# A change to a kernel

A Trainium2 kernel in Tile. Each change is traced through the code before it is run; then its result is given, and at the end why.

## The inputs

From the reference program:

~~~python
kernel_name = 'mk_sandwich_d1_jaxref_r2_46a774'
_drawn_inputs = setup_inputs
def setup_inputs(seed: int=0):
    np.random.seed(seed)
    _w = jnp.asarray
    def _L0_attn_setup():
        import jax, jax.numpy as jnp
        import numpy as np
        from jax import lax
        B, T, D, H = (4, 2048, 512, 16)
        d = D // H
        key = jax.random.key(seed)
        k0, k1, k2, k3, k4 = jax.random.split(key, 5)
        s = 1.0 / np.sqrt(D)
        x = jax.random.normal(k0, (B, T, D), dtype=jnp.float32)
        Wv = jax.random.normal(k1, (D, D), dtype=jnp.float32) * s
        Wo = jax.random.normal(k2, (D, D), dtype=jnp.float32) * s
        Wg = jax.random.normal(k3, (H, D), dtype=jnp.float32) * s
        Wb = jax.random.normal(k4, (H, D), dtype=jnp.float32) * s
        return {'x': x, 'Wv': Wv, 'Wo': Wo, 'Wg': Wg, 'Wb': Wb}
    _L0_attn_in = _L0_attn_setup()
    def _L0_ffn_setup():
        import jax, jax.numpy as jnp
        import numpy as np
        LN_EPS = 0.001
        EPS = 1e-05
        QB = 128.0
        def ste_round(x):
            return x + jax.lax.stop_gradient(jnp.round(x) - x)
        key = jax.random.key(seed)
        k1, k2 = jax.random.split(key)
        x = jax.random.normal(k1, (4, 4096, 512), dtype=jnp.float32)
        weight = jax.random.normal(k2, (512, 512), dtype=jnp.float32) * 0.02
        ln_gamma = jnp.ones((512,), dtype=jnp.float32)
        ln_beta = jnp.zeros((512,), dtype=jnp.float32)
        return {'x': x, 'weight': weight, 'ln_gamma': ln_gamma, 'ln_beta': ln_beta}
    _L0_ffn_in = _L0_ffn_setup()
    _d = {'L0_attn_x': _L0_attn_in['x'], 'L0_attn_Wv': _L0_attn_in['Wv'], 'L0_attn_Wo': _L0_attn_in['Wo'], 'L0_attn_Wg': _L0_attn_in['Wg'], 'L0_attn_Wb': _L0_attn_in['Wb'], 'L0_ffn_weight': _L0_ffn_in['weight'], 'L0_ffn_ln_gamma': _L0_ffn_in['ln_gamma'], 'L0_ffn_ln_beta': _L0_ffn_in['ln_beta']}
    _x0 = _d['L0_attn_x']
    _d['L0_attn_x'] = jax.random.normal(jax.random.fold_in(jax.random.key(seed), 1), (4, 4096, 512), dtype=_x0.dtype)
    del _x0
    return _d
def setup_inputs(seed=0):
    import zlib
    import numpy as np
    out = dict(_drawn_inputs(seed))
    spreads = {'L0_ffn_ln_gamma': (1.0, 0.2), 'L0_ffn_ln_beta': (0.0, 0.1)}
    factors = {}
    for name, (base, spread) in spreads.items():
        noise = np.random.default_rng([zlib.crc32(name.encode()), seed]).standard_normal(out[name].shape)
        drawn = base * np.exp(spread * noise) if base else spread * noise
        out[name] = jnp.asarray(drawn.astype(out[name].dtype))
    for name, factor in factors.items():
        out[name] = (out[name] * factor).astype(out[name].dtype)
    return out
~~~

## The kernel

This version passes the check below.

~~~python
from contextlib import ExitStack
import concourse.bass as bass
import concourse.tile as tile
from concourse import bass_isa, mybir
from concourse.masks import make_identity
from concourse._compat import with_exitstack
F32 = mybir.dt.float32
AF = mybir.ActivationFunctionType
ALU = mybir.AluOpType
AX = mybir.AxisListType
P = 128
LN_EPS_OUTER = 1e-5
LN_EPS_FFN = 1e-3
EPS = 1e-5
QB = 128.0
ROUND = 12582912.0
@with_exitstack
def kernel_body(
    ctx: ExitStack,
    tc: tile.TileContext,
    x: bass.AP,
    wv: bass.AP,
    wo: bass.AP,
    wg: bass.AP,
    wb: bass.AP,
    wf: bass.AP,
    ln_g: bass.AP,
    ln_b: bass.AP,
    out: bass.AP,
):
    nc = tc.nc
    B, T, D = x.shape
    H = wg.shape[0]
    DH = D // H
    KC = D // P
    NU = T // DH
    HQ = P // DH
    NQ = H // HQ
    assert D == 512 and DH == 32 and HQ == B == 4 and T % (4 * DH) == 0
    const = ctx.enter_context(tc.tile_pool(name="const", bufs=1))
    dram = ctx.enter_context(tc.tile_pool(name="dram", bufs=1, space=bass.MemoryType.DRAM))
    psum = ctx.enter_context(tc.tile_pool(name="psum", bufs=4, space=bass.MemoryType.PSUM))
    x1_d = dram.tile([NU, P, D], F32, name="x1_d")
    xn_d = dram.tile([NU, P, D], F32, name="xn_d")
    h_d = dram.tile([NU, P, D], F32, name="h_d")
    v_d = dram.tile([NU, P, D], F32, name="v_d")
    def bank(name):
        return psum.tile([P, 512], F32, tag="bank", name=name)
    def quad(name):
        return psum.tile([P, 4, 512], F32, tag="quad", name=name, bufs=1)
    ident = const.tile([P, P], F32, name="ident")
    make_identity(nc, ident)
    mhalf = const.tile([P, H], F32, name="mhalf")
    nc.gpsimd.memset(mhalf, -0.5)
    gmax = const.tile([P, NU], F32, name="gmax")
    negm = const.tile([P, NU], F32, name="negm")
    lng = const.tile([P, KC], F32, name="lng")
    lnb = const.tile([P, KC], F32, name="lnb")
    with nc.allow_non_contiguous_dma(reason="two short vectors, once"):
        nc.sync.dma_start(out=lng, in_=ln_g.rearrange("(k p) -> p k", p=P))
        nc.sync.dma_start(out=lnb, in_=ln_b.rearrange("(k p) -> p k", p=P))
    wq = const.tile([P, KC, D], F32, name="wq")
    nc.sync.dma_start(out=wq, in_=wf.rearrange("(k p) u -> p k u", p=P))
    beta = const.tile([P, 1], F32, name="beta")
    eps2 = const.tile([P, 1], F32, name="eps2")
    def bcast(ap, shape, axis):
        return ap.unsqueeze(axis).to_broadcast(shape)
    def quarters(b):
        return slice(b * DH, (b + 1) * DH)
    def power(pool, t, name):
        r = pool.tile([P, 1], F32, tag="rstd", name=f"rstd_{name}")
        nc.gpsimd.tensor_tensor(r, t, mhalf[:, 0:1], ALU.pow)
        return r
    def rstd_of(pool, var, eps, name):
        t = pool.tile([P, 1], F32, tag="vpe", name=f"vpe_{name}")
        nc.gpsimd.tensor_scalar_add(t, var, eps)
        return power(pool, t, name)
    def mean_var(pool, src, name):
        st = pool.tile([P, 6], F32, tag="st", name=f"st_{name}")
        nc.vector.bn_stats(st, src)
        mv = pool.tile([P, 2], F32, tag="mv", name=f"mv_{name}")
        nc.vector.bn_aggr(mv, st)
        return mv
    with ExitStack() as ph1:
        once = ph1.enter_context(tc.tile_pool(name="once", bufs=1))
        mneg = once.tile([P, DH], F32, name="mneg")
        diag = once.tile([P, DH], F32, name="diag")
        nc.gpsimd.memset(mneg, -1.0)
        nc.gpsimd.memset(diag, 1.0)
        for b in range(B):
            s = quarters(b)
            nc.gpsimd.affine_select(
                out=mneg[s, :], in_=mneg[s, :], compare_op=ALU.is_gt, fill=0.0,
                base=0, pattern=[[1, DH]], channel_multiplier=-1,
            )
        wvbT = once.tile([P, KC, D + 2 * H], F32, name="wvbT")
        woT = once.tile([P, KC, D], F32, name="woT")
        with tc.tile_pool(name="raw", bufs=2) as rawp:
            for w, wt, n in ((wv, wvbT, "wv"), (wo, woT, "wo")):
                raw = rawp.tile([P, KC, D], F32, tag="raw", name=f"raw_{n}")
                nc.sync.dma_start(out=raw, in_=w.rearrange("(o p) i -> p o i", p=P))
                for k in range(KC):
                    ps = bank(f"ps_{n}_{k}")
                    for o in range(KC):
                        nc.tensor.transpose(
                            ps[:, o * P : (o + 1) * P], raw[:, o, k * P : (k + 1) * P], ident
                        )
                    nc.scalar.copy(wt[:, k, 0:D], ps)
            for w, wt, n in ((wb, wvbT[:, :, D : D + H], "wb"), (wg, wvbT[:, :, D + H :], "wg")):
                raw = rawp.tile([H, D], F32, tag="raw_s", name=f"raw_{n}")
                nc.sync.dma_start(out=raw, in_=w)
                ps = bank(f"ps_{n}")
                for k in range(KC):
                    nc.tensor.transpose(
                        ps[:, k * H : (k + 1) * H], raw[:, k * P : (k + 1) * P], ident[:H, :H]
                    )
                nc.scalar.copy(wt, ps[:, : KC * H].rearrange("p (k h) -> p k h", k=KC))
        wm = once.tile([P, KC], F32, name="wm")
        nc.vector.tensor_reduce(wm, woT, AX.X, ALU.add)
        nc.vector.tensor_scalar_mul(wm, wm, -1.0 / D)
        nc.vector.tensor_tensor(woT, woT, bcast(wm, [P, KC, D], 2), ALU.add)
        part = once.tile([P, KC], F32, name="part")
        nc.vector.tensor_reduce(part, wq, AX.X, ALU.add, apply_absolute_value=True)
        nc.vector.tensor_reduce(beta, part, AX.X, ALU.add)
        bsum = once.tile([P, 1], F32, name="bsum")
        nc.gpsimd.partition_all_reduce(bsum, beta, P, bass_isa.ReduceOp.add)
        nc.vector.tensor_scalar_mul(beta, bsum, 1.0 / (D * D))
        rbeta = once.tile([P, 1], F32, name="rbeta")
        nc.vector.tensor_scalar_add(rbeta, beta, EPS)
        nc.vector.reciprocal(rbeta, rbeta)
        nc.vector.tensor_scalar(wq, wq, rbeta, ROUND, ALU.mult, ALU.add)
        nc.vector.tensor_scalar(wq, wq, ROUND, 1.0, ALU.subtract, ALU.min)
        nc.vector.tensor_scalar_max(wq, wq, -1.0)
        nc.vector.tensor_reduce(part, wq, AX.X, ALU.add)
        nc.vector.tensor_scalar_mul(part, part, -1.0 / D)
        nc.vector.tensor_tensor(wq, wq, bcast(part, [P, KC, D], 2), ALU.add)
        nc.vector.tensor_tensor(eps2, beta, beta, ALU.mult)
        nc.vector.reciprocal(eps2, eps2)
        nc.vector.tensor_scalar_mul(eps2, eps2, LN_EPS_OUTER)
        S = once.tile([P, B, NQ, P], F32, name="state")
        nc.vector.memset(S, 0.0)
        NBD = 2
        tbds = []
        for i in range(NBD):
            t_ = once.tile([P, H, P], F32, name=f"tbd_{i}")
            nc.gpsimd.memset(t_, 0.0)
            tbds.append(t_)
        wk = ph1.enter_context(tc.tile_pool(name="wk", bufs=2))
        stat = ph1.enter_context(tc.tile_pool(name="stat", bufs=6))
        cx = [{} for _ in range(NU)]
        sizes = [2, 2, 4, 4, 4]
        NP = 4
        sizes += [2 * NP] * ((NU - sum(sizes)) // (2 * NP))
        firsts = [sum(sizes[:g]) for g in range(len(sizes))]
        assert sum(sizes) == NU
        pairs = {}
        by_seq = "p k (b t) -> p k b t"
        by_head = "p (h d) -> p h d"
        half = D // 2
        HH = H // 2
        def load(i):
            xt = wk.tile([P, D], F32, tag="x", name=f"x_{i}", bufs=4)
            cx[i]["x"] = xt
            for b in range(B):
                nc.sync.dma_start(out=xt[quarters(b), :], in_=x[b, i * DH : (i + 1) * DH, :])
        def x_stats(i):
            cx[i]["mv"] = mean_var(stat, cx[i]["x"], f"a{i}")
        def x_norm(i):
            my = cx[i]
            mv = my.pop("mv")
            rs = rstd_of(stat, mv[:, 1:2], LN_EPS_OUTER, f"a{i}")
            nc.gpsimd.tensor_scalar_mul(negm[:, i : i + 1], mv[:, 0:1], -1.0)
            nb = stat.tile([P, 1], F32, tag="nb", name=f"nb_a{i}")
            nc.gpsimd.tensor_tensor(nb, negm[:, i : i + 1], rs, ALU.mult)
            my["rs"], my["nb"] = rs, nb
        def keys(i):
            my = cx[i]
            my["h"] = wk.tile([P, D], F32, tag="h", name=f"h_{i}")
            nc.scalar.activation(my["h"], my.pop("x"), AF.Identity, bias=my["nb"], scale=my["rs"])
            nc.sync.dma_start(out=h_d[i], in_=my["h"])
        def keys_turn(i):
            my = cx[i]
            h = my["h"]
            ps = bank(f"ps_hT_{i}")
            for k in range(KC):
                nc.tensor.transpose(ps[:, k * P : (k + 1) * P], h[:, k * P : (k + 1) * P], ident)
            hT = wk.tile([P, KC, P], F32, tag="hT", name=f"hT_{i}", bufs=3)
            hN = wk.tile([P, KC, P], F32, tag="hN", name=f"hN_{i}", bufs=3)
            my["hT"], my["hN"] = hT, hN
            nc.scalar.copy(hT.rearrange("p k t -> p (k t)"), ps)
            nc.scalar.copy(
                hN.rearrange(by_seq, b=B)[:, :, :, : DH - 1],
                ps.rearrange("p (k b t) -> p k b t", k=KC, b=B)[:, :, :, 1:],
            )
            if i > 0:
                nc.gpsimd.tensor_copy(
                    cx[i - 1]["hN"].rearrange(by_seq, b=B)[:, :, :, DH - 1 :],
                    hT.rearrange(by_seq, b=B)[:, :, :, 0:1],
                )
            if i == NU - 1:
                nc.gpsimd.memset(hN.rearrange(by_seq, b=B)[:, :, :, DH - 1 :], 0.0)
        def key_squares(i):
            my = cx[i]
            my["sq"] = wk.tile([P, D], F32, tag="sq", name=f"sq_{i}", bufs=1)
            nc.scalar.activation(my["sq"], my.pop("h"), AF.Square)
        def key_sums(i):
            my = cx[i]
            my["ss"] = stat.tile([P, H], F32, tag="ss", name=f"ss_{i}")
            nc.vector.tensor_reduce(
                my["ss"], my.pop("sq").rearrange(by_head, h=H), AX.X, ALU.add
            )
        def key_norms(i):
            my = cx[i]
            ss = my.pop("ss")
            nc.gpsimd.tensor_scalar_max(ss, ss, 1e-24)
            rn = stat.tile([P, H], F32, tag="rn", name=f"rn_{i}")
            nc.gpsimd.tensor_tensor(rn, ss, mhalf, ALU.pow)
            nrm = stat.tile([P, H], F32, tag="nrm", name=f"nrm_{i}")
            nc.gpsimd.tensor_tensor(nrm, ss, rn, ALU.mult)
            my["rn"], my["nrm"] = rn, nrm
        def values(i):
            my = cx[i]
            if i == 0:
                ps = bank("ps_g0")
                for k in range(KC):
                    nc.tensor.matmul(
                        ps[:, :H], lhsT=my["hT"][:, k, :], rhs=wvbT[:, k, D + H :],
                        start=(k == 0), stop=(k == KC - 1),
                    )
                my["gate"] = once.tile([P, H], F32, name="g0")
                nc.scalar.activation(my["gate"], ps[:, :H], AF.Sigmoid)
            my["v"] = wk.tile([P, D], F32, tag="v", name=f"v_{i}")
            my["ps_v"] = ps = bank(f"ps_v1_{i}")
            for k in range(KC):
                nc.tensor.matmul(
                    ps[:, : half + 2 * H], lhsT=my["hN"][:, k, :], rhs=wvbT[:, k, half:],
                    start=(k == 0), stop=(k == KC - 1),
                )
            gb = stat.tile([P, 2, H], F32, tag="gb", name=f"gb_{i}")
            nc.scalar.activation(
                gb, ps[:, half : half + 2 * H].rearrange("p (a h) -> p a h", a=2), AF.Sigmoid
            )
            gr = stat.tile([P, H], F32, tag="gr", name=f"gr_{i}", bufs=22)
            first = my["gate"] if i == 0 else cx[i - 1]["gate"]
            nc.sync.dma_start(out=gr[1:, :], in_=gb[: P - 1, 1, :])
            nc.sync.dma_start(
                out=gr[::DH, :], in_=first[(0 if i == 0 else DH - 1) :: DH, :]
            )
            my["beta"], my["gate"], my["gr"] = gb[:, 0, :], gb[:, 1, :], gr
        def values_out(i, lo):
            my = cx[i]
            s = slice(lo, lo + half)
            hs = slice(lo // DH, lo // DH + HH)
            nc.vector.tensor_tensor(
                my["v"][:, s].rearrange(by_head, h=HH),
                my.pop("ps_v")[:, :half].rearrange(by_head, h=HH),
                bcast(my["nrm"][:, hs], [P, HH, DH], 2), ALU.mult,
            )
            if lo == 0:
                nc.sync.dma_start(out=v_d[i], in_=my.pop("v"))
        def values_rest(i):
            my = cx[i]
            my["ps_v"] = ps = bank(f"ps_v0_{i}")
            for k in range(KC):
                nc.tensor.matmul(
                    ps[:, :half], lhsT=my["hN"][:, k, :], rhs=wvbT[:, k, :half],
                    start=(k == 0), stop=(k == KC - 1),
                )
        def writes(i):
            my = cx[i]
            bet = stat.tile([P, H], F32, tag="bet", name=f"bet_{i}", bufs=22)
            nc.gpsimd.tensor_tensor(bet, my["beta"], my["rn"], ALU.mult)
            nc.gpsimd.tensor_tensor(bet, bet, my["rn"], ALU.mult)
            my["bet"] = bet
            mb = wk.tile([P, H, DH], F32, tag="mb", name=f"mb_{i}", bufs=1)
            nc.gpsimd.tensor_tensor(
                mb.rearrange("p (j q) t -> p j q t", j=HQ),
                bcast(bet.rearrange("p (q j) -> p j q", j=HQ), [P, HQ, NQ, DH], 3),
                mneg.unsqueeze(1).unsqueeze(1).to_broadcast([P, HQ, NQ, DH]), ALU.mult,
            )
            my["mb"] = mb
        def gates(i):
            gr = cx[i]["gr"]
            nc.gpsimd.tensor_tensor(gr, gr, cx[i]["rn"], ALU.mult)
        def grams(i):
            my = cx[i]
            hT = my["hT"]
            my["ps_g"] = ps = quad(f"ps_gram_{i}")
            for q in range(NQ):
                for j in range(HQ):
                    rows = quarters(j)
                    nc.tensor.matmul(
                        ps[:, j, q * P : (q + 1) * P], lhsT=hT[rows, q, :],
                        rhs=hT[rows, q, :], start=True, stop=True,
                    )
        def blocks(i):
            my = cx[i]
            if i % 2 == 0:
                pairs[i // 2] = wk.tile(
                    [P, 2, H, DH], F32, tag="nat", name=f"nat_{i}", bufs=NP + 1
                )
            nat = pairs[i // 2][:, i % 2]
            ps = my.pop("ps_g")
            for b in range(B):
                s = quarters(b)
                nc.scalar.copy(
                    nat[s].rearrange("p (j q) t -> p j q t", j=HQ),
                    ps[s].rearrange("p j (q t) -> p j q t", q=NQ)[:, :, :, s],
                )
            my["nat"] = nat
        def masked(i):
            nat = cx[i].pop("nat")
            nc.gpsimd.tensor_tensor(nat, nat, cx[i].pop("mb"), ALU.mult)
        def invert(g):
            np_ = sizes[g] // 2
            pair = firsts[g] // 2
            na = wk.tile([P, NP, DH, DH], F32, tag="na", name=f"na_{g}", bufs=1)[:, :np_]
            def into(a):
                nc.vector.transpose(na[:, a], pairs.pop(pair + a).rearrange("p u h t -> p t (u h)"))
            def product(s, prs):
                m = DH - 1 - s
                pr = wk.tile([P, NP * (DH // 2) ** 2], F32, tag="pr", name=f"pr_{g}_{s}", bufs=1)
                prs[s] = pr[:, : np_ * m * s].rearrange("p (a t n) -> p a t n", a=np_, n=s)
                nc.vector.tensor_tensor(
                    prs[s], bcast(na[:, :, s + 1 :, s], [P, np_, m, s], 3),
                    bcast(na[:, :, s, :s], [P, np_, m, s], 2), ALU.mult,
                )
            def add(s, prs):
                nc.vector.tensor_tensor(
                    na[:, :, s + 1 :, :s], na[:, :, s + 1 :, :s], prs.pop(s), ALU.add
                )
            def ones():
                nc.vector.tensor_copy(
                    na.rearrange("p a t s -> p a (t s)")[:, :, :: DH + 1],
                    bcast(diag, [P, np_, DH], 1),
                )
            def out(a):
                q = wk.tile([P, 2, H, DH], F32, tag="q", name=f"q_{g}_{a}", bufs=NP + 1)
                nc.vector.transpose(q.rearrange("p u h t -> p t (u h)"), na[:, a])
                for w in range(2):
                    cx[2 * (pair + a) + w]["q"] = q[:, w]
            START = 190
            prs = {}
            ops = [(2 * DH * DH, into, (a,)) for a in range(np_)]
            for s in range(1, DH - 1):
                size = START + np_ * s * (DH - 1 - s)
                ops += [(size, product, (s, prs)), (size, add, (s, prs))]
            ops += [(START, ones, ())] + [(2 * DH * DH, out, (a,)) for a in range(np_)]
            whole = sum(o[0] for o in ops)
            for size, f, args in ops:
                f(*args)
                yield size / whole
        inv = {"ops": None, "done": 0.0, "due": 0.0, "steps": 1}
        def inverses(share):
            inv["due"] += share / inv["steps"]
            while inv["ops"] is not None and inv["done"] < inv["due"] - 1e-9:
                d = next(inv["ops"], None)
                if d is None:
                    inv["ops"] = None
                else:
                    inv["done"] += d
        def fetch(i):
            my = cx[i]
            for t, src in (("h", h_d), ("v", v_d)):
                my[t] = wk.tile([P, D], F32, tag=f"{t}2", name=f"{t}2_{i}", bufs=3)
                nc.sync.dma_start(out=my[t], in_=src[i])
        def expand(i):
            q = cx[i].pop("q")
            for b in range(B):
                s = quarters(b)
                nc.scalar.copy(tbds[i % NBD][s, :, s], q[s])
        def apply(i):
            my = cx[i]
            tbd = tbds[i % NBD]
            psu = bank(f"ps_u_{i}")
            psw = bank(f"ps_w_{i}")
            for qq in range(NQ):
                for src, ps in ((my["v"], psu), (my["h"], psw)):
                    for j in range(HQ):
                        hd = qq * HQ + j
                        nc.tensor.matmul(
                            ps[quarters(j), qq * P : (qq + 1) * P],
                            lhsT=src[:, hd * DH : (hd + 1) * DH], rhs=tbd[:, j * NQ + qq, :],
                            start=True, stop=True,
                        )
            ut = wk.tile([P, NQ, P], F32, tag="ut", name=f"ut_{i}", bufs=1)
            nc.scalar.copy(ut.rearrange("p q t -> p (q t)"), psu)
            wt = wk.tile([P, NQ, P], F32, tag="wt", name=f"wt_{i}", bufs=1)
            nc.scalar.mul(wt.rearrange("p q t -> p (q t)"), psw, -1.0)
            my["ut"], my["wt"] = ut, wt
        def errors(i):
            my = cx[i]
            ut, wt = my.pop("ut"), my.pop("wt")
            ps = bank(f"ps_f_{i}")
            for q in range(NQ):
                nc.tensor.matmul(
                    ps[:, q * P : (q + 1) * P], lhsT=ut[:, q, :], rhs=ident, is_transpose=True,
                    start=(q == 0), stop=False, skip_group_check=True,
                )
            for q in range(NQ):
                for b in range(B):
                    s = quarters(b)
                    nc.tensor.matmul(
                        ps[s, q * P : (q + 1) * P], lhsT=wt[:, q, s], rhs=S[:, b, q, :],
                        start=False, stop=(q == NQ - 1), skip_group_check=True,
                    )
            if i < NU - 1:
                my["e"] = wk.tile([P, D], F32, tag="e", name=f"e_{i}", bufs=1)
                nc.vector.tensor_tensor(
                    my["e"].rearrange(by_head, h=H), ps.rearrange(by_head, h=H),
                    bcast(my["bet"], [P, H, DH], 2), ALU.mult,
                )
            my["o"] = wk.tile([P, D], F32, tag="o", name=f"o_{i}")
            nc.vector.tensor_tensor(my["o"], my["v"], ps, ALU.subtract)
        def outputs(i):
            o3 = cx[i]["o"].rearrange(by_head, h=H)
            nc.gpsimd.tensor_tensor(o3, o3, bcast(cx[i]["gr"], [P, H, DH], 2), ALU.mult)
        def grow(i):
            my = cx[i]
            if i == NU - 1:
                return
            h, e = my["h"], my.pop("e")
            psd = quad(f"ps_ds_{i}")
            for q in range(NQ):
                for b in range(B):
                    s = quarters(b)
                    nc.tensor.matmul(
                        psd[:, b, q * P : (q + 1) * P], lhsT=h[s, q * P : (q + 1) * P],
                        rhs=e[s, q * P : (q + 1) * P], start=True, stop=True,
                    )
            for j in range(HQ):
                s = quarters(j)
                nc.vector.tensor_tensor(
                    S[s, :, :, s], psd[s].rearrange("p b (q d) -> p b q d", q=NQ)[:, :, :, s],
                    S[s, :, :, s], ALU.add,
                )
        def again(i):
            xr = wk.tile([P, D], F32, tag="xr", name=f"xr_{i}", bufs=3)
            cx[i]["xr"] = xr
            for b in range(B):
                nc.sync.dma_start(out=xr[quarters(b), :], in_=x[b, i * DH : (i + 1) * DH, :])
        def turned(i, src, name):
            ps = bank(f"ps_{name}_{i}")
            for k in range(KC):
                nc.tensor.transpose(ps[:, k * P : (k + 1) * P], src[:, k * P : (k + 1) * P], ident)
            return ps
        def squares(i, src, name, **kw):
            junk = wk.tile([P, D], F32, tag="junk", name=f"junk_{name}{i}", bufs=1)
            acc = stat.tile([P, 1], F32, tag="acc", name=f"acc_{name}{i}")
            nc.scalar.activation(junk, src, AF.Square, accum_out=acc, **kw)
            return acc
        def out_turn(i):
            my = cx[i]
            ps = turned(i, my.pop("o"), "oT")
            my["oT"] = wk.tile([P, KC, P], F32, tag="oT", name=f"oT_{i}", bufs=1)
            nc.scalar.copy(my["oT"].rearrange("p k t -> p (k t)"), ps)
        def project(i):
            my = cx[i]
            oT = my.pop("oT")
            my["ps_wo"] = ps = bank(f"ps_wo_{i}")
            for k in range(KC):
                nc.tensor.matmul(
                    ps, lhsT=oT[:, k, :], rhs=woT[:, k, :], start=(k == 0), stop=(k == KC - 1)
                )
            var = squares(i, ps, "b", scale=D**-0.5)
            my["rs_b"] = rstd_of(stat, var, LN_EPS_OUTER, f"b{i}")
        def residual(i):
            my = cx[i]
            x1 = wk.tile([P, D], F32, tag="x1", name=f"x1_{i}", bufs=6)
            nc.vector.scalar_tensor_tensor(
                x1, my.pop("ps_wo"), my.pop("rs_b"), my.pop("xr"), op0=ALU.mult, op1=ALU.add
            )
            nc.sync.dma_start(out=x1_d[i], in_=x1)
            my["x1"] = x1
        def x1_stats(i):
            my = cx[i]
            var = squares(i, my["x1"], "c", bias=negm[:, i : i + 1])
            t = stat.tile([P, 1], F32, tag="vpe", name=f"vpe_c{i}")
            nc.gpsimd.tensor_scalar(
                t, var, (1.0 + LN_EPS_FFN) / D, LN_EPS_OUTER * LN_EPS_FFN, ALU.mult, ALU.add
            )
            rs = power(stat, t, f"c{i}")
            nb = stat.tile([P, 1], F32, tag="nb", name=f"nb_c{i}")
            nc.gpsimd.tensor_tensor(nb, negm[:, i : i + 1], rs, ALU.mult)
            my["rs"], my["nb"] = rs, nb
        def x1_norm(i):
            my = cx[i]
            my["h3"] = wk.tile([P, D], F32, tag="h3", name=f"h3_{i}")
            nc.scalar.activation(
                my["h3"], my["x1"], AF.Identity, bias=my["nb"], scale=my["rs"]
            )
        def x1_turn(i):
            my = cx[i]
            ps = turned(i, my.pop("h3"), "xn")
            my["xn"] = xn = wk.tile([P, D], F32, tag="xn", name=f"xn_{i}", bufs=3)
            for k in range(KC):
                nc.scalar.activation(
                    xn[:, k * P : (k + 1) * P], ps[:, k * P : (k + 1) * P], AF.Identity,
                    bias=lnb[:, k : k + 1], scale=lng[:, k : k + 1],
                )
        def largest(i):
            xn = cx[i]["xn"]
            nc.vector.tensor_reduce(
                gmax[:, i : i + 1], xn, AX.X, ALU.max, apply_absolute_value=True
            )
            nc.sync.dma_start(out=xn_d[i], in_=xn)
        def ternary(i):
            my = cx[i]
            xn = my.pop("xn")
            my["ps_y"] = ps = bank(f"ps_y_{i}")
            for k in range(KC):
                nc.tensor.matmul(
                    ps, lhsT=xn[:, k * P : (k + 1) * P], rhs=wq[:, k, :],
                    start=(k == 0), stop=(k == KC - 1),
                )
            var = squares(i, ps, "y", scale=D**-0.5)
            t = stat.tile([P, 1], F32, tag="vpe", name=f"vpe_y{i}")
            nc.gpsimd.tensor_tensor(t, var, eps2, ALU.add)
            my["rs_y"] = power(stat, t, f"y{i}")
        def finish(i):
            my = cx[i]
            y = wk.tile([P, D], F32, tag="y", name=f"y_{i}")
            nc.vector.scalar_tensor_tensor(
                y, my.pop("ps_y"), my.pop("rs_y"), my.pop("x1"), op0=ALU.mult, op1=ALU.add
            )
            for b in range(B):
                nc.sync.dma_start(out=out[b, i * DH : (i + 1) * DH, :], in_=y[quarters(b), :])
        BACK, AHEAD = "chain's unit", "unit of the blocks"
        plan = (
            (AHEAD, 5, load), (BACK, 2, fetch), (BACK, 0, again),
            (BACK, 0, errors), (AHEAD, -1, blocks), (BACK, -1, out_turn), (AHEAD, 2, keys),
            (AHEAD, 1, key_squares), (AHEAD, 0, values), (BACK, -2, x1_stats),
            (BACK, 0, outputs), (AHEAD, -1, masked), (AHEAD, 0, writes),
            (AHEAD, 0, values_out, half), (AHEAD, 1, key_sums), (BACK, 0, grow),
            (BACK, -5, finish),
            (AHEAD, 3, x_stats), (BACK, 2, expand), (BACK, -2, x1_norm), (BACK, -1, project),
            0.15, (BACK, -1, residual),
            (AHEAD, 2, keys_turn), (AHEAD, 1, key_norms), (AHEAD, 3, x_norm),
            (AHEAD, -1, gates), (AHEAD, 0, values_rest), (AHEAD, 0, values_out, 0),
            (BACK, -3, x1_turn), 0.35, (BACK, -3, largest), (BACK, -4, ternary),
            (BACK, 1, apply), (AHEAD, 0, grams), 0.5,
        )
        FAR = 4 * NP + 3
        steps = [(None, k) for k in range(-5, 3)]
        for i in range(-3, NU + 6):
            k = steps[-1][1] + 1
            steps.append((i, k))
            if -3 < i and k < i + FAR:
                steps.append((None, k + 1))
        at_k = {k: n for n, (_, k) in enumerate(steps)}
        at_i = {i: n for n, (i, _) in enumerate(steps)}
        ready = [at_k[f + n] + 1 for f, n in zip(firsts, sizes)]
        spans = []
        for g, f in enumerate(firsts):
            begin = max(ready[g], spans[-1][1] if g else 0)
            end = at_i[f - 2]
            if g + 1 < len(sizes):
                end = min(end, max(begin + 1, ready[g + 1]))
            assert begin < end
            spans.append((begin, end))
        traced = nc.cur_bb.bb.instructions
        last = {}
        nosync = mybir.DependencyInfo(mybir.DependencyClass.NoSync, mybir.DependencyReason.DATA)
        for n, (i, k) in enumerate(steps):
            seen = len(traced)
            for g, (begin, end) in enumerate(spans):
                if begin == n:
                    inv.update(ops=invert(g), done=0.0, due=0.0, steps=end - begin)
            for item in plan:
                if isinstance(item, float):
                    inverses(item)
                    continue
                base = i if item[0] == BACK else k
                if base is not None and 0 <= base + item[1] < NU:
                    item[2](base + item[1], *item[3:])
            if any(end == n + 1 for _, end in spans):
                inverses(1.0)
            for ins in traced[seen:]:
                if ins.engine in last:
                    tc.add_manual_dep(ins, last[ins.engine], nosync, reason="in the order given")
                last[ins.engine] = ins.name
        for n in range(2):
            y = wk.tile([P, D], F32, tag="y", name=f"y_free{n}")
            nc.gpsimd.memset(y[:, 0:1], 0.0)
    with ExitStack() as ph2:
        once = ph2.enter_context(tc.tile_pool(name="once2", bufs=1))
        wk = ph2.enter_context(tc.tile_pool(name="wk2", bufs=1))
        TOP = QB - EPS
        gpart = once.tile([P, 1], F32, name="gpart")
        nc.vector.tensor_reduce(gpart, gmax, AX.X, ALU.max)
        gamma = once.tile([P, 1], F32, name="gamma")
        nc.gpsimd.partition_all_reduce(gamma, gpart, P, bass_isa.ReduceOp.max)
        qs = once.tile([P, 1], F32, name="qs")
        nc.vector.reciprocal(qs, gamma)
        nc.vector.tensor_scalar_mul(qs, qs, QB)
        ys = once.tile([P, 1], F32, name="ys")
        nc.vector.tensor_scalar(ys, gamma, beta, 1.0 / QB, ALU.mult, ALU.mult)
        ys2 = once.tile([P, 1], F32, name="ys2")
        nc.vector.tensor_tensor(ys2, ys, ys, ALU.mult)
        num = once.tile([P, NU], mybir.dt.int32, name="num")
        nc.gpsimd.iota(num, pattern=[[1, NU]], base=0, channel_multiplier=0)
        col = once.tile([P, NU], F32, name="col")
        nc.vector.tensor_copy(col, num)
        nc.gpsimd.iota(num[:, 0:1], pattern=[[1, 1]], base=0, channel_multiplier=1)
        row = once.tile([P, 1], F32, name="row")
        nc.vector.tensor_copy(row, num[:, 0:1])
        ahead = once.tile([P, NU], F32, name="ahead")
        nc.vector.tensor_scalar(ahead, col, row, None, ALU.is_gt)
        ps = bank("ps_gm")
        nc.tensor.transpose(ps[:, :P], gmax, ident)
        umax = once.tile([P, 1], F32, name="umax")
        nc.vector.tensor_reduce(umax, ps[:, :P], AX.X, ALU.max)
        again_ = once.tile([P, 1], F32, name="again")
        nc.vector.tensor_scalar(again_, umax, qs, TOP, ALU.mult, ALU.is_le)
        nc.vector.tensor_scalar(again_, again_, -1.0, 1.0, ALU.mult, ALU.add)
        ps = bank("ps_place")
        nc.tensor.matmul(ps[:, 0:1], lhsT=ahead, rhs=again_, start=True, stop=True)
        place = once.tile([P, 1], F32, name="place")
        nc.vector.tensor_copy(place, ps[:, 0:1])
        hit = once.tile([P, NU + 1], F32, name="hit")
        nc.vector.tensor_scalar(hit[:, :NU], col, place, again_, ALU.is_equal, ALU.mult)
        both = once.tile([P, 2], F32, name="both")
        nc.vector.tensor_copy(both[:, 0:1], row)
        nc.vector.memset(both[:, 1:2], 1.0)
        ps = bank("ps_list")
        nc.tensor.matmul(ps[0:1, :NU], lhsT=both[:, 0:1], rhs=hit[:, :NU], start=True, stop=True)
        nc.tensor.matmul(ps[0:1, NU : NU + 1], lhsT=both[:, 1:2], rhs=again_, start=True, stop=True)
        todo = once.tile([1, NU + 1], mybir.dt.int32, name="todo")
        nc.vector.tensor_copy(todo, ps[0:1, : NU + 1])
        count = nc.values_load(
            todo[0:1, NU : NU + 1], min_val=0, max_val=NU,
            skip_runtime_bounds_check_because="a count of units",
        )
        with tc.For_i(0, count, 1) as n:
            u = nc.values_load(
                todo[0:1, bass.ds(n, 1)], engines=[mybir.EngineType.SP], min_val=0,
                max_val=NU - 1, skip_runtime_bounds_check_because="the number of a unit",
            )
            xq = wk.tile([P, D], F32, tag="xq", name="xq")
            nc.sync.dma_start(out=xq, in_=xn_d[bass.ds(u, 1)].rearrange("o p d -> (o p) d"))
            x1 = wk.tile([P, D], F32, tag="x1", name="x1")
            nc.sync.dma_start(out=x1, in_=x1_d[bass.ds(u, 1)].rearrange("o p d -> (o p) d"))
            nc.vector.tensor_scalar(xq, xq, qs, TOP, ALU.mult, ALU.min)
            nc.vector.tensor_scalar_max(xq, xq, -TOP)
            ps = bank("ps_again")
            for k in range(KC):
                nc.tensor.matmul(
                    ps, lhsT=xq[:, k * P : (k + 1) * P], rhs=wq[:, k, :],
                    start=(k == 0), stop=(k == KC - 1),
                )
            y = wk.tile([P, D], F32, tag="y", name="y_again")
            var = wk.tile([P, 1], F32, tag="var", name="var")
            nc.scalar.activation(y, ps, AF.Square, scale=D**-0.5, accum_out=var)
            nc.gpsimd.tensor_scalar(var, var, ys2, LN_EPS_OUTER, ALU.mult, ALU.add)
            nc.gpsimd.tensor_tensor(var, var, mhalf[:, 0:1], ALU.pow)
            nc.gpsimd.tensor_tensor(var, var, ys, ALU.mult)
            nc.vector.scalar_tensor_tensor(y, ps, var, x1, op0=ALU.mult, op1=ALU.add)
            for b in range(B):
                nc.sync.dma_start(out=out[b, bass.ds(u * DH, DH), :], in_=y[quarters(b), :])
_INS = [
    "L0_attn_x", "L0_attn_Wv", "L0_attn_Wo", "L0_attn_Wg", "L0_attn_Wb",
    "L0_ffn_weight", "L0_ffn_ln_gamma", "L0_ffn_ln_beta",
]
def kernel(**inputs):
    import numpy as _np
    import concourse.bacc as _bacc
    import concourse.tile as _tile
    from concourse import mybir as _mybir
    from concourse.bass_utils import run_bass_kernel_spmd as _run
    nc = _bacc.Bacc("TRN2", target_bir_lowering=False, num_devices=1)
    arrays, args = {}, []
    for name in _INS:
        a = _np.ascontiguousarray(inputs[name])
        arrays[f"in_{name}_dram"] = a
        args.append(nc.dram_tensor(f"in_{name}_dram", a.shape, _mybir.dt.from_np(a.dtype), kind="ExternalInput").ap())
    shape = tuple(inputs["L0_attn_x"].shape)
    args.append(nc.dram_tensor("out_0_dram", shape, _mybir.dt.float32, kind="ExternalOutput").ap())
    with _tile.TileContext(nc, schedule_with_timeline_sim=True) as tc:
        kernel_body(tc, *args)
    r = _run(nc, [arrays], core_ids=[0])
    return r.results[0]["out_0_dram"]
~~~

## The check

Each version is built for the chip and then run in the instruction-level simulator with its race detector on. The run must end, and the outputs must be finite and agree with the reference within bounds. A version can fail by a data race, a semaphore race, a deadlock, NaN or inf, wrong values, a read of memory that it has not written, or a refusal by the build. The simulator fills memory that was never written with NaN and refuses most reads of bytes that still belong to an earlier tile. Tile gives a tile its slot at its first write; tiles of one tag take their slots in the order in which the code first writes them, while other ready work may be reordered; a deadlock over slots is found when the kernel is built. The race detector takes semaphore waits and drains, with what follows from them, as order. Queue order serves between TensorE's matmuls and transposes, except in the row-tile case below; on another engine it does not order a compute instruction's write after an earlier compute instruction's read, whatever the distance. It also counts as data races, when nothing orders them, two engines on one PSUM bank and 32-partition quadrant, reads included; two matmuls from different row tiles of one tiling mode into one bank and quadrant; and two Pool instructions in which different Q7 cores both read or both write the same 16 partitions, the cores being counted from each operand's start partition. A wait on an engine's compute instruction covers its earlier compute instructions. Most reads of SBUF or PSUM bytes last written under another tensor's name are refused, padding included.

## Change 1, to the kernel above

~~~diff
--- before.py
+++ after.py
@@ -56,11 +56,7 @@
     negm = const.tile([P, NU], F32, name="negm")
     lng = const.tile([P, KC], F32, name="lng")
     lnb = const.tile([P, KC], F32, name="lnb")
-    with nc.allow_non_contiguous_dma(reason="two short vectors, once"):
-        nc.sync.dma_start(out=lng, in_=ln_g.rearrange("(k p) -> p k", p=P))
-        nc.sync.dma_start(out=lnb, in_=ln_b.rearrange("(k p) -> p k", p=P))
     wq = const.tile([P, KC, D], F32, name="wq")
-    nc.sync.dma_start(out=wq, in_=wf.rearrange("(k p) u -> p k u", p=P))
     beta = const.tile([P, 1], F32, name="beta")
     eps2 = const.tile([P, 1], F32, name="eps2")
     def bcast(ap, shape, axis):
@@ -93,62 +89,17 @@
                 out=mneg[s, :], in_=mneg[s, :], compare_op=ALU.is_gt, fill=0.0,
                 base=0, pattern=[[1, DH]], channel_multiplier=-1,
             )
-        wvbT = once.tile([P, KC, D + 2 * H], F32, name="wvbT")
-        woT = once.tile([P, KC, D], F32, name="woT")
-        with tc.tile_pool(name="raw", bufs=2) as rawp:
-            for w, wt, n in ((wv, wvbT, "wv"), (wo, woT, "wo")):
-                raw = rawp.tile([P, KC, D], F32, tag="raw", name=f"raw_{n}")
-                nc.sync.dma_start(out=raw, in_=w.rearrange("(o p) i -> p o i", p=P))
-                for k in range(KC):
-                    ps = bank(f"ps_{n}_{k}")
-                    for o in range(KC):
-                        nc.tensor.transpose(
-                            ps[:, o * P : (o + 1) * P], raw[:, o, k * P : (k + 1) * P], ident
-                        )
-                    nc.scalar.copy(wt[:, k, 0:D], ps)
-            for w, wt, n in ((wb, wvbT[:, :, D : D + H], "wb"), (wg, wvbT[:, :, D + H :], "wg")):
-                raw = rawp.tile([H, D], F32, tag="raw_s", name=f"raw_{n}")
-                nc.sync.dma_start(out=raw, in_=w)
-                ps = bank(f"ps_{n}")
-                for k in range(KC):
-                    nc.tensor.transpose(
-                        ps[:, k * H : (k + 1) * H], raw[:, k * P : (k + 1) * P], ident[:H, :H]
-                    )
-                nc.scalar.copy(wt, ps[:, : KC * H].rearrange("p (k h) -> p k h", k=KC))
-        wm = once.tile([P, KC], F32, name="wm")
-        nc.vector.tensor_reduce(wm, woT, AX.X, ALU.add)
-        nc.vector.tensor_scalar_mul(wm, wm, -1.0 / D)
-        nc.vector.tensor_tensor(woT, woT, bcast(wm, [P, KC, D], 2), ALU.add)
-        part = once.tile([P, KC], F32, name="part")
-        nc.vector.tensor_reduce(part, wq, AX.X, ALU.add, apply_absolute_value=True)
-        nc.vector.tensor_reduce(beta, part, AX.X, ALU.add)
-        bsum = once.tile([P, 1], F32, name="bsum")
-        nc.gpsimd.partition_all_reduce(bsum, beta, P, bass_isa.ReduceOp.add)
-        nc.vector.tensor_scalar_mul(beta, bsum, 1.0 / (D * D))
-        rbeta = once.tile([P, 1], F32, name="rbeta")
-        nc.vector.tensor_scalar_add(rbeta, beta, EPS)
-        nc.vector.reciprocal(rbeta, rbeta)
-        nc.vector.tensor_scalar(wq, wq, rbeta, ROUND, ALU.mult, ALU.add)
-        nc.vector.tensor_scalar(wq, wq, ROUND, 1.0, ALU.subtract, ALU.min)
-        nc.vector.tensor_scalar_max(wq, wq, -1.0)
-        nc.vector.tensor_reduce(part, wq, AX.X, ALU.add)
-        nc.vector.tensor_scalar_mul(part, part, -1.0 / D)
-        nc.vector.tensor_tensor(wq, wq, bcast(part, [P, KC, D], 2), ALU.add)
-        nc.vector.tensor_tensor(eps2, beta, beta, ALU.mult)
-        nc.vector.reciprocal(eps2, eps2)
-        nc.vector.tensor_scalar_mul(eps2, eps2, LN_EPS_OUTER)
         S = once.tile([P, B, NQ, P], F32, name="state")
-        nc.vector.memset(S, 0.0)
         NBD = 2
         tbds = []
         for i in range(NBD):
-            t_ = once.tile([P, H, P], F32, name=f"tbd_{i}")
-            nc.gpsimd.memset(t_, 0.0)
-            tbds.append(t_)
+            tbds.append(once.tile([P, H, P], F32, name=f"tbd_{i}"))
+        wvbT = once.tile([P, KC, D + 2 * H], F32, name="wvbT")
+        woT = once.tile([P, KC, D], F32, name="woT")
         wk = ph1.enter_context(tc.tile_pool(name="wk", bufs=2))
         stat = ph1.enter_context(tc.tile_pool(name="stat", bufs=6))
         cx = [{} for _ in range(NU)]
-        sizes = [2, 2, 4, 4, 4]
+        sizes = [4, 6, 6]
         NP = 4
         sizes += [2 * NP] * ((NU - sum(sizes)) // (2 * NP))
         firsts = [sum(sizes[:g]) for g in range(len(sizes))]
@@ -266,6 +217,8 @@
                     ps[:, :half], lhsT=my["hN"][:, k, :], rhs=wvbT[:, k, :half],
                     start=(k == 0), stop=(k == KC - 1),
                 )
+        def masks(i):
+            return nc.vector if i < sizes[0] else nc.gpsimd
         def writes(i):
             my = cx[i]
             bet = stat.tile([P, H], F32, tag="bet", name=f"bet_{i}", bufs=22)
@@ -273,7 +226,7 @@
             nc.gpsimd.tensor_tensor(bet, bet, my["rn"], ALU.mult)
             my["bet"] = bet
             mb = wk.tile([P, H, DH], F32, tag="mb", name=f"mb_{i}", bufs=1)
-            nc.gpsimd.tensor_tensor(
+            masks(i).tensor_tensor(
                 mb.rearrange("p (j q) t -> p j q t", j=HQ),
                 bcast(bet.rearrange("p (q j) -> p j q", j=HQ), [P, HQ, NQ, DH], 3),
                 mneg.unsqueeze(1).unsqueeze(1).to_broadcast([P, HQ, NQ, DH]), ALU.mult,
@@ -310,7 +263,7 @@
             my["nat"] = nat
         def masked(i):
             nat = cx[i].pop("nat")
-            nc.gpsimd.tensor_tensor(nat, nat, cx[i].pop("mb"), ALU.mult)
+            masks(i).tensor_tensor(nat, nat, cx[i].pop("mb"), ALU.mult)
         def invert(g):
             np_ = sizes[g] // 2
             pair = firsts[g] // 2
@@ -525,6 +478,68 @@
             )
             for b in range(B):
                 nc.sync.dma_start(out=out[b, i * DH : (i + 1) * DH, :], in_=y[quarters(b), :])
+        raws = {}
+        def bring(name, w):
+            r = raws[name] = [
+                wk.tile([P, 2, H, DH], F32, tag="q", name=f"raw_{name}{n}", bufs=NP + 1)
+                .rearrange("p u h t -> p u (h t)") for n in range(2)
+            ]
+            src = w.rearrange("(o p) i -> p o i", p=P)
+            for n in range(2):
+                nc.sync.dma_start(out=r[n], in_=src[:, 2 * n : 2 * n + 2, :])
+        def bring_small(name, w):
+            raws[name] = wk.tile([P, D], F32, tag="xr", name=f"raw_{name}", bufs=3)[:H]
+            nc.sync.dma_start(out=raws[name], in_=w)
+        def turn_weight(name, wt, sums=None):
+            r = raws.pop(name)
+            for k in range(KC):
+                ps = bank(f"ps_{name}_{k}")
+                for o in range(KC):
+                    nc.tensor.transpose(
+                        ps[:, o * P : (o + 1) * P], r[o // 2][:, o % 2, k * P : (k + 1) * P], ident
+                    )
+                if sums is None:
+                    nc.scalar.copy(wt[:, k, 0:D], ps)
+                else:
+                    nc.scalar.activation(
+                        wt[:, k, 0:D], ps, AF.Identity, accum_out=sums[:, k : k + 1]
+                    )
+        def turn_small(name, wt):
+            r = raws.pop(name)
+            ps = bank(f"ps_{name}")
+            for k in range(KC):
+                nc.tensor.transpose(
+                    ps[:, k * H : (k + 1) * H], r[:, k * P : (k + 1) * P], ident[:H, :H]
+                )
+            nc.scalar.copy(wt, ps[:, : KC * H].rearrange("p (k h) -> p k h", k=KC))
+        def centred(w, sums):
+            nc.vector.tensor_scalar_mul(sums, sums, -1.0 / D)
+            for k in range(KC):
+                nc.scalar.activation(w[:, k, :], w[:, k, :], AF.Identity, bias=sums[:, k : k + 1])
+        wm = once.tile([P, KC], F32, name="wm")
+        part = once.tile([P, KC], F32, name="part")
+        bsum = once.tile([P, 1], F32, name="bsum")
+        rbeta = once.tile([P, 1], F32, name="rbeta")
+        def ternary_scale():
+            nc.vector.tensor_reduce(part, wq, AX.X, ALU.add, apply_absolute_value=True)
+            nc.vector.tensor_reduce(bsum, part, AX.X, ALU.add)
+            ones = wk.tile([P, D], F32, tag="junk", name="ones", bufs=1)
+            nc.gpsimd.memset(ones[:, :P], 1.0 / (D * D))
+            ps = bank("ps_beta")
+            nc.tensor.matmul(ps[:, 0:1], lhsT=ones[:, :P], rhs=bsum, start=True, stop=True)
+            nc.scalar.copy(beta, ps[:, 0:1])
+        def ternary_round():
+            nc.vector.tensor_scalar_add(rbeta, beta, EPS)
+            nc.vector.reciprocal(rbeta, rbeta)
+            nc.vector.tensor_scalar(wq, wq, rbeta, ROUND, ALU.mult, ALU.add)
+            nc.vector.tensor_scalar(wq, wq, ROUND, 1.0, ALU.subtract, ALU.min)
+        def ternary_centre():
+            nc.vector.tensor_scalar_max(wq, wq, -1.0)
+            nc.vector.tensor_reduce(part, wq, AX.X, ALU.add)
+            centred(wq, part)
+            nc.vector.tensor_tensor(eps2, beta, beta, ALU.mult)
+            nc.vector.reciprocal(eps2, eps2)
+            nc.vector.tensor_scalar_mul(eps2, eps2, LN_EPS_OUTER)
         BACK, AHEAD = "chain's unit", "unit of the blocks"
         plan = (
             (AHEAD, 5, load), (BACK, 2, fetch), (BACK, 0, again),
@@ -540,16 +555,30 @@
             (BACK, -3, x1_turn), 0.35, (BACK, -3, largest), (BACK, -4, ternary),
             (BACK, 1, apply), (AHEAD, 0, grams), 0.5,
         )
+        lead = (
+            (AHEAD, 5, load), (AHEAD, 1, key_squares), (AHEAD, 2, keys), (AHEAD, 3, x_stats),
+            (AHEAD, 3, x_norm), (AHEAD, 0, values), (AHEAD, 1, key_sums), (AHEAD, 1, key_norms),
+            (AHEAD, -1, blocks), (AHEAD, 2, keys_turn), (AHEAD, -1, masked), 0.3,
+            (AHEAD, 0, values_out, half), (AHEAD, 0, values_rest), (AHEAD, 0, writes), 0.35,
+            (AHEAD, 0, values_out, 0), (AHEAD, -1, gates), (AHEAD, 0, grams), 0.35,
+        )
         FAR = 4 * NP + 3
-        steps = [(None, k) for k in range(-5, 3)]
-        for i in range(-3, NU + 6):
-            k = steps[-1][1] + 1
-            steps.append((i, k))
-            if -3 < i and k < i + FAR:
-                steps.append((None, k + 1))
-        at_k = {k: n for n, (_, k) in enumerate(steps)}
-        at_i = {i: n for n, (i, _) in enumerate(steps)}
-        ready = [at_k[f + n] + 1 for f, n in zip(firsts, sizes)]
+        START = sizes[0] + 6
+        steps = [(None, k) for k in range(START)]
+        def most(i):
+            held = [f for p, f in zip(firsts, firsts[1:]) if p - 2 >= i]
+            return held[0] + 2 * (NP + 1) if held else NU + FAR + 6
+        k = START - 1
+        for i in range(-2, NU + 6):
+            more = k < min(i + FAR, most(i))
+            k += more
+            steps.append((i, k if more else None))
+            if k < min(i + FAR, most(i + 1)):
+                k += 1
+                steps.append((None, k))
+        at_k = {k: n for n, (_, k) in enumerate(steps) if k is not None}
+        at_i = {i: n for n, (i, _) in enumerate(steps) if i is not None}
+        ready = [at_k[f + n] for f, n in zip(firsts, sizes)]
         spans = []
         for g, f in enumerate(firsts):
             begin = max(ready[g], spans[-1][1] if g else 0)
@@ -561,24 +590,62 @@
         traced = nc.cur_bb.bb.instructions
         last = {}
         nosync = mybir.DependencyInfo(mybir.DependencyClass.NoSync, mybir.DependencyReason.DATA)
+        done = set()
+        def do(f, *args):
+            if (f, args) not in done and 0 <= args[0] < NU:
+                done.add((f, args))
+                f(*args)
+        def in_order(seen):
+            for ins in traced[seen:]:
+                if ins.engine in last:
+                    tc.add_manual_dep(ins, last[ins.engine], nosync, reason="in the order given")
+                last[ins.engine] = ins.name
+            return len(traced)
+        seen = len(traced)
+        do(load, 0), do(load, 1)
+        bring("wv", wv)
+        bring_small("wb", wb), bring_small("wg", wg)
+        do(load, 2), do(load, 3)
+        nc.sync.dma_start(out=wq, in_=wf.rearrange("(k p) u -> p k u", p=P))
+        bring("wo", wo)
+        with nc.allow_non_contiguous_dma(reason="two short vectors, once"):
+            nc.sync.dma_start(out=lng, in_=ln_g.rearrange("(k p) -> p k", p=P))
+            nc.sync.dma_start(out=lnb, in_=ln_b.rearrange("(k p) -> p k", p=P))
+        nc.vector.memset(S, 0.0)
+        for f in (x_stats, x_norm, keys, keys_turn, key_squares):
+            do(f, 0)
+        for f in (x_stats, x_norm, keys):
+            do(f, 1)
+        do(load, 4)
+        do(key_sums, 0), do(key_norms, 0)
+        turn_weight("wv", wvbT)
+        do(keys_turn, 1), do(key_squares, 1)
+        turn_small("wb", wvbT[:, :, D : D + H])
+        turn_small("wg", wvbT[:, :, D + H :])
+        do(x_stats, 2), do(x_norm, 2)
+        for t_ in tbds:
+            nc.vector.memset(t_, 0.0)
+        between = {
+            0: (ternary_scale,), 1: (lambda: turn_weight("wo", woT, wm), ternary_round),
+            2: (lambda: centred(woT, wm), ternary_centre),
+        }
+        seen = in_order(seen)
         for n, (i, k) in enumerate(steps):
-            seen = len(traced)
             for g, (begin, end) in enumerate(spans):
                 if begin == n:
                     inv.update(ops=invert(g), done=0.0, due=0.0, steps=end - begin)
-            for item in plan:
+            for item in lead if i is None else plan:
                 if isinstance(item, float):
                     inverses(item)
                     continue
                 base = i if item[0] == BACK else k
-                if base is not None and 0 <= base + item[1] < NU:
-                    item[2](base + item[1], *item[3:])
+                if base is not None:
+                    do(item[2], base + item[1], *item[3:])
             if any(end == n + 1 for _, end in spans):
                 inverses(1.0)
-            for ins in traced[seen:]:
-                if ins.engine in last:
-                    tc.add_manual_dep(ins, last[ins.engine], nosync, reason="in the order given")
-                last[ins.engine] = ins.name
+            for f in between.get(n, ()):
+                f()
+            seen = in_order(seen)
         for n in range(2):
             y = wk.tile([P, D], F32, tag="y", name=f"y_free{n}")
             nc.gpsimd.memset(y[:, 0:1], 0.0)
~~~

### Trace

1. Hunks in order.
 - The DMAs of `lng`, `lnb` and `wq` leave the top.
 - The weight set-up block and the gpsimd memsets of `tbds` go; `sizes` becomes `[4, 6, 6]`.
 - `masks(i)` puts `mb` and the `nat` product on Vector for i < 4.
 - New helpers `bring`, `bring_small`, `turn_weight`, `turn_small`, `centred`, `ternary_*` borrow tags `q` (5 slots), `xr` (3), `junk` (1) and `bank` (4).
 - A `lead` plan serves steps with i None, and the step list is rebuilt with `most(i)`, which can give `(i, None)`.
 - `do`, `in_order`, a prologue and `between` are new.

2. Sizes. T = 4096 and DH = 32, so NU = 128. 4+6+6 = 16, and 14 groups of 8 make 128; `assert sum(sizes) == NU` holds. `firsts` = 0, 4, 10, 16, 24, ..., 120. The new outer `START` = 10 is distinct from the local `START = 190` in `invert`.

3. Borrowed slots. Are the raws gone before `q` tiles need their places? raw_wv takes 2 of 5 and raw_wo 2. wv is turned in the prologue and wo in `between[1]`. The first `out` of group 0 comes near step 9. raw_wb and raw_wg take 2 of 3 `xr` slots and are turned in the prologue. `ones` writes and reads only `[:, :P]` of `junk`. These close.

4. Operands. Vector `tensor_tensor` on `[P, 4, 4, 32]` has three free dimensions, like `product`'s `[P, np_, m, s]`, and its inputs are in SBUF starting at partition 0. Scalar reads PSUM in `turn_weight` and `nc.scalar.copy(beta, ps[:, 0:1])`, which the engine may do. `accum_out` gives the row sums that `tensor_reduce` gave. `ones` is 2^-18, exact, so the matmul gives the mean of |w| on every partition. Legal and equal in value.

5. First writes. `wvbT` is full (wv, wb, wg) before step 0's `values(0)`. `S` and both `tbds` are zeroed in the prologue. `wq`, `woT` and `eps2` are finished by `between[2]`, long before `project` or `ternary`. `hN` of unit 0 gets its last column from the prologue's `keys_turn(1)`. Nothing unwritten is read.

6. Coverage of `lead`. Step 0: `key_squares(1)` is already in `done`; `keys(2)` uses the prologue's `x_norm(2)`; `keys_turn(2)` follows; `key_sums(1)` and `key_norms(1)` follow. `sq` has one slot: `key_sums(0)` precedes `key_squares(1)`. `x` has 4 slots: `load(4)` comes after `keys(0)`. `mb` has one slot: `masked` precedes `writes` in both plans. This closes.

7. The step list by hand. n = 0..9 give k = 0..9.
 - i=-2: `most` = 4+10 = 14, so (-2,10), then (None,11).
 - i=-1: (-1,12), (None,13). i=0: (0,14), (None,15).
 - i=1: limit 20, (1,16), (None,17). i=2: limit 20, (2,18), (None,19).
 - i=3: (3,20), (None,21). i=4: (4,22), (None,23).
 - i=5: 23 < 24, (5,24). i=6: (6,25). i=7: 25 < min(26,26), (7,26).
 - i=8: `most(8)`: p = 10 has p-2 = 8 >= 8, f = 16, so 26. 26 < 26 is false, so the step is (8, None), n = 27.
 - Then `most(9)` = 24+10 = 34 and 26 < 27, so (None,27), n = 28.
 - i=9: (9,28), and from there k = i+19. At i = 14 the limit 34 exceeds 32, so no further None appears there; the same pattern repeats with groups of 8.

8. Spans. g0: 4 to 10. g1: 10 to 16. g2: 16 to 24. g3: 24 to 33 (at_k[32] = 33). Each ends at or before `at_i[f-2]`, which is 10, 18, 27, 34. Dropping the `+ 1` in `ready` is harmless: `masked` of the last unit stands before the first share in both plans. At n = 23 the `q` tiles live are pairs 6-7 and 8-9 plus three new, 5 in all. Fits.

9. What does step (8, None) do to tiles that pass from one k step to the next? `if base is not None:` skips every AHEAD item. Step n = 26, (7,26), ends with `(AHEAD, 0, grams)`: `grams(26)` does `my["ps_g"] = ps = quad(...)`. The tag `quad` has `bufs=1`. Its reader is `blocks(26)`, an AHEAD -1 item, which needs k = 27, that is n = 28.

10. Between them, n = 27 runs the BACK items with i = 8. `(BACK, 0, grow)` calls `grow(8)`; 8 < NU - 1, so `psd = quad(f"ps_ds_{i}")` is written by matmuls. That first write needs the sole slot, still held by ps_gram_26 until the Scalar copies of `blocks(26)` have read it. In every step with a k, `blocks` stands ahead of `grow` in `plan`, so the slot is freed first; in a lead step no `grow` runs. Only (8, None) breaks this.

11. Could `blocks(26)` be hoisted ahead of `grow(8)`? `in_order` adds a dependency from each instruction to the previous one of its engine. On Scalar, `blocks(26)` in n = 28 therefore follows n = 27's `squares(i, ps, "b", ...)` of `project(7)`. That reads ps_wo_7, written by TensorE matmuls which in the TensorE chain follow `grow(8)`'s matmuls. The ring closes: grow(8) needs the slot, the slot needs blocks(26), blocks(26) follows project(7)'s Scalar square, which follows project(7)'s matmuls, which follow grow(8). No schedule breaks it.

12. Other rings at n = 27. `nat`, `gr` and `bet` (20 live of 22) and `bank` (ps_y plus the current ones) stay within their counts. No race stands out: Tile places the waits for the moved accesses.

13. Weighing. The weight moves, the Vector masks and the spans hold. The single `quad` slot at step (8, None) is requested while its holder's only reader is chained behind the requester. The forecast is a deadlock over slots, found when the kernel is built and certain on every schedule.

Verdict before the run: it deadlocks (chance of passing: 4 in 100).

### Result

The version deadlocked.

~~~text
DeadlockException: Deadlock detected!
Tile ps_ds_8_4182 (needed by I-4183, InstMatmult from kernel.py::380) is waiting for a slot of tag 'quad' of pool 'psum' (bufs=1); all of that tag's slots are held by ps_gram_26_4110.
If the tiles on a line above must be live at the same time, raise bufs= for their tag or give some of them another tag.
  line 745, in kernel: with _tile.TileContext(nc, schedule_with_timeline_sim=True) as tc:
~~~

## Trying a fix

Steps 9 to 11 found this: the message's ps_ds_8 waits for the one `quad` slot, held by ps_gram_26, because step (8, None) runs `grow(8)` and skips `blocks(26)`. The repair issues `blocks(26)` before `grow(8)`, leaving the step list and its limits intact.

~~~diff
--- before.py
+++ after.py
@@ -635,4 +635,6 @@
                 if begin == n:
                     inv.update(ops=invert(g), done=0.0, due=0.0, steps=end - begin)
+            if k is None:
+                do(blocks, steps[n - 1][1])
             for item in lead if i is None else plan:
                 if isinstance(item, float):
~~~

The Scalar copies of `blocks(26)` now precede `grow(8)`, and `done` keeps n = 28 from repeating them. The early copy opens nat pair 13. Group 3 begins at n = 24, and its four `into` calls, 0.121 of the work, fall within that step's share of 1/9, so only pair 12 is also held of five slots. The `mb`, `rstd` and `bank` counts stay within bounds. A later fault that the deadlock hid is the remaining risk, judged moderate. Chance of passing: 80 in 100.

The patched version passed the check.

The pass confirms that `blocks(26)` ahead of `grow(8)` cures the fault and that the check finds no other; the patched version was not run on a chip. It gives up no part of the change and needs no second place: (8, None) is the one such step. "fall within that step's share of 1/9" is false: 0.121 exceeds 0.111. Three calls reach 0.091, so `while` runs the fourth in that step.

## Why change 1 failed

The limit behind (8, None) is `most(8)`, from the pair p = 10, f = 16; `if base is not None:` then skips the AHEAD half.

The rule, from the code and the message: the last reader of the tile in a single slot must not wait, through the engine orders that `in_order` forces and through data, on the next writer of its tag. Before the change each chain step carried its own k, and `plan` places `blocks` ahead of `grow`, so the read stood ahead of that writer and the rule held.

On a chip. The build stops while the instructions are being ordered, so no program exists and nothing reaches a chip.

The trace in hindsight. The verdict was right. Step 7 decided it by unrolling the loop to `(8, None)`; steps 9 to 11 named the two tiles and the ring.

Step 12 is false in its count: "`gr` and `bet` (20 live of 22)". At n = 27 `values` and `writes` are skipped, so units 8 to 26 are live, 19 of each. `gr` reaches 20 in steps such as `(7, 26)`, where `values` runs before `outputs`; `errors` reads `bet` before `writes` makes the next, so `bet` peaks at 19. Both stay within 22.

The patched version keeps the weight moves, the Vector masks and the step list, and its pass shows that they hold in the check.

To carry over. When a change rebuilds the step list of a software pipeline, unroll it through each point where its limit changes and look for a step that skips one half of the plan. For each tag shared by both halves whose slots can all be held there, as with `bufs=1`, check that no remaining reader of the tile whose slot must be freed waits, through the forced engine orders and data, on the next writer.
